# A change to a kernel

A Trainium2 kernel in raw Bass for eight cores. Each change is traced through the code before it is run; then its result is given, and at the end why.

## The inputs

From the reference program:

~~~python
kernel_name = 'mk_recurrent_d1_jaxref_2048_cbf732'
def setup_inputs(seed: int = 0):
    np.random.seed(seed)
    _w = jnp.asarray
    def _L0_attn_setup():
        import jax, jax.numpy as jnp
        import numpy as np
        D_MODEL = 2048
        NHEAD = 16
        LN_EPS = 1e-05
        key = jax.random.key(seed)
        ks = jax.random.split(key, 6)
        scale = 1.0 / np.sqrt(D_MODEL)
        return {'x': jax.random.normal(ks[0], (4, 4096, D_MODEL), dtype=jnp.float32), 'Wq': jax.random.normal(ks[1], (D_MODEL, D_MODEL), dtype=jnp.float32) * scale, 'Wv': jax.random.normal(ks[2], (D_MODEL, D_MODEL), dtype=jnp.float32) * scale, 'Wg': jax.random.normal(ks[3], (D_MODEL, D_MODEL), dtype=jnp.float32) * scale, 'Wo': jax.random.normal(ks[4], (D_MODEL, D_MODEL), dtype=jnp.float32) * scale, 'beta': jnp.full((NHEAD,), -0.2, dtype=jnp.float32), 'ln_g': jnp.ones((D_MODEL,), dtype=jnp.float32), 'ln_b': jnp.zeros((D_MODEL,), dtype=jnp.float32)}
    _L0_attn_in = _L0_attn_setup()
    def _L0_ffn_setup():
        import jax, jax.numpy as jnp
        import numpy as np
        DIM = 2048
        INNER = 4 * DIM
        EPS = 1e-05
        def simple_rms_norm(x):
            d = x.shape[-1]
            n = jnp.linalg.norm(x, axis=-1, keepdims=True)
            return x / jnp.maximum(n, 1e-12) * jnp.sqrt(jnp.asarray(d, x.dtype))
        def activation_quant(x):
            scale = 127.0 / jnp.clip(jnp.max(jnp.abs(x), axis=-1, keepdims=True), EPS)
            return jnp.clip(jnp.round(x * scale), -128, 127) / scale
        def weight_quant(w):
            scale = 1.0 / jnp.clip(jnp.mean(jnp.abs(w)), EPS)
            return jnp.clip(jnp.round(w * scale), -1, 1) / scale
        def ste(x, q):
            return x + jax.lax.stop_gradient(q - x)
        def bitlinear158(x, w):
            xn = simple_rms_norm(x)
            xq = ste(xn, activation_quant(xn))
            wq = ste(w, weight_quant(w))
            return jnp.einsum('bsi,oi->bso', xq, wq)
        key = jax.random.key(seed)
        k1, k2, k3 = jax.random.split(key, 3)
        x = jax.random.normal(k1, (4, 2048, DIM), dtype=jnp.float32)
        w1 = jax.random.normal(k2, (INNER, DIM), dtype=jnp.float32) * DIM ** (-0.5)
        w2 = jax.random.normal(k3, (DIM, INNER), dtype=jnp.float32) * INNER ** (-0.5)
        return {'x': x, 'w1': w1, 'w2': w2}
    _L0_ffn_in = _L0_ffn_setup()
    _d = {
        "L0_attn_x": _L0_attn_in["x"],
        "L0_attn_Wq": _L0_attn_in["Wq"],
        "L0_attn_Wv": _L0_attn_in["Wv"],
        "L0_attn_Wg": _L0_attn_in["Wg"],
        "L0_attn_Wo": _L0_attn_in["Wo"],
        "L0_attn_beta": _L0_attn_in["beta"],
        "L0_attn_ln_g": _L0_attn_in["ln_g"],
        "L0_attn_ln_b": _L0_attn_in["ln_b"],
        "L0_ffn_w1": _L0_ffn_in["w1"],
        "L0_ffn_w2": _L0_ffn_in["w2"],
    }
    _x0 = _d["L0_attn_x"]
    _d["L0_attn_x"] = jax.random.normal(jax.random.fold_in(jax.random.key(seed), 1), (2, 16384, 2048), dtype=_x0.dtype)
    del _x0
    return _d
~~~

## The kernel

This version passes the check below. Parts that the changes do not touch are left out, as marked.

~~~python
import numpy as np
import ml_dtypes
import concourse.bass as bass
import concourse.mybir as mybir
from concourse.bass_utils import run_bass_kernel_spmd
from contextlib import ExitStack
F32 = mybir.dt.float32
BF16 = mybir.dt.bfloat16
FP8 = mybir.dt.float8e4
I32 = mybir.dt.int32
AF = mybir.ActivationFunctionType
ALU = mybir.AluOpType
AX = mybir.AxisListType
D = 2048
INNER = 8192
NCORE = 8
TOK = 4096
PREF = 12288
NPT = PREF // 128
NT = 512
LN_EPS = 1e-5
SQD = 45.254833995939045
SQI = 90.50966799187809
Q, GV, GG, GO = 0, 1, 2, 3
# ... lines 25 to 33 left out
        self.sem, self.n, self.table = sem, 0, table
    def up(self, *name, k=1):
        self.n += k
        if name:
            self.table[name] = self.n
        return k
    def mark(self, *name):
        self.table[name] = self.n
    def at(self, *name):
        return self.table.get(name, 1)
# ... lines 44 to 47 left out
def abs_share(st, s):
    if st == 0:
        return [ABS_BASE[0] + g for g in share(ABS_SHARE[0], s - 48, 16)] if s >= 48 else []
    return [ABS_BASE[st] + g for g in share(ABS_SHARE[st], s)]
PREF_HOME = [0, 1, 2, 3, 0, 1, 2, 3, 0, 1, 2, 4, 0, 1, 2, 4, 0, 1, 4, 0, 1, 4, 0, 1]
def slot_step(k):
    return 16 + (k - 12) * 30 // 12
def slot_at(s):
    return [k for k in range(12, 25) if slot_step(k) == s]
# ... lines 57 to 66 stand in the diff
    return share(QUANT_SHARE[st], s)
# ... lines 68 to 97 left out
    for qd, first in ((6, 8), (7, 24)):
# ... lines 99 to 113 left out
def _program(nc, tables):
    def dt(name, shape, dtyp, kind):
        return nc.dram_tensor(name, shape, dtyp, kind=kind).ap()
    x_d = dt("xr", [TOK, D], F32, "ExternalInput")
    xT_d = dt("xT", [8, 16, 128, NT], F32, "ExternalInput")
# ... lines 119 to 133 left out
    with ExitStack() as ctx:
        base = (nc.sbuf_base + 63) // 64 * 64
        spot = [0]
        def at(name, width, dtyp, off):
            return nc.alloc_sbuf_tensor_at(name, [128, width], dtyp, offset=base + off)
        OX, OY, ORING, OZ = 0, 65536, 131072, 147456
        OXT, OROW, OMACC, OBG, OQST, OP, OSM = 163840, 172032, 176128, 178176, 194560, 198656, 206848
        xn = at("xn", 32768, BF16, OX)
# ... lines 142 to 145 left out
        xs = [at(f"xs{i}", 2048, F32, OZ + 8192 * i if i < 2 else OY + 8192 * (i - 2)) for i in range(4)]
        xt = [at(f"xt{i}", 512, F32, OXT + 2048 * i) for i in range(4)]
# ... lines 148 to 159 stand in the diff
        St = [at(f"St{i}", 512, F32, OP + 2048 * i) for i in range(2)]
        sqt = [at(f"sqt{i}", 512, F32, OP + 4096 + 2048 * i) for i in range(2)]
        gate = [at(f"gate{i}", 512, BF16, OP + 1024 * i) for i in range(4)]
# ... lines 163 to 165 left out
        xq = [at(f"xq{i}", 8192, BF16, OX + 16384 * i) for i in range(2)]
# ... lines 167 to 189 left out
        def small(name, width, dtyp=F32):
            size = {F32: 4, BF16: 2}[dtyp]
            t = at(name, width, dtyp, OSM + spot[0])
            spot[0] += (width * size + 31) // 32 * 32
            return t
        ident = small("identsb", 128)
# ... lines 196 to 207 left out
        MEAN = small("MEAN", 32)
        VAR = small("VAR", 32)
        RS = small("RS", 32)
# ... lines 211 to 219 stand in the diff
        pln = [small(f"pln{i}", 4) for i in range(2)]
        pbias = [small(f"pbias{i}", 4) for i in range(2)]
        psx = [small(f"psx{i}", 4) for i in range(2)]
        ptm = small("ptm", 4)
        expc = [small(f"expc{i}", 64) for i in range(2)]
        BASE = [small(f"BASE{i}", 64, BF16) for i in range(2)]
# ... lines 226 to 230 left out
        ps = [ctx.enter_context(nc.psum_tensor(f"ps{i}", [128, 512], F32)) for i in range(8)]
        def tally(name):
            return Tally(ctx.enter_context(nc.semaphore(name)), tables.setdefault(name, {}))
        T = tally("t_done")
        V = tally("v_done")
        S = tally("s_done")
        CL = tally("consts_loaded")
        XS = [tally(f"x_loaded{i}") for i in range(4)]
        XT = [tally(f"xt_loaded{i}") for i in range(4)]
        XP = [tally(f"xq_loaded{i}") for i in range(4)]
        P = tally("p_done")
# ... lines 242 to 252 left out
        def xn_at(c, n):
            return xn[:, 2048 * c + 512 * n:2048 * c + 512 * n + 512]
# ... lines 255 to 281 left out
            return w2_d[(i - 64) // 2, :, 2048 * (i % 2) + 1024 * hh:2048 * (i % 2) + 1024 * hh + 1024]
# ... lines 283 to 320 stand in the diff
                    b.wait_ge(T.sem, T.at("pz", 22))
                elif g < 260:
# ... lines 323 to 329 left out
            def load_pair(j):
                if j >= 2:
# ... lines 332 to 347 stand in the diff
            for st in (GV, GG, GO):
                for s in range(64):
# ... lines 350 to 363 stand in the diff
                        load_pair(QUANT_BASE[st] + j)
# ... lines 365 to 401 left out
        def pool(b):
# ... lines 403 to 407 left out
            def load_pref(g):
                old = home_before(g)
# ... lines 410 to 425 stand in the diff
                if c == 0:
                    b.tensor_copy(tok(sumy, n), y_at(c, n)).then_inc(P.sem, P.up("sumy", hf, s))
                else:
                    b.wait_ge(P.sem, P.at("sumy", hf, s - 4))
                    b.tensor_tensor(tok(sumy, n), tok(sumy, n), y_at(c, n), ALU.add).then_inc(P.sem, P.up("sumy", hf, s))
            def add_square(hf, s):
# ... lines 432 to 435 left out
                b.tensor_tensor(tok(sumq, n), tok(sumq, n), sqt[s % 2][:, :], ALU.add).then_inc(P.sem, P.up("sumq", hf, s))
            b.wait_ge(XS[3].sem, XS[3].at("x", 3))
            load_pref(0)
            for c in range(4):
# ... lines 440 to 450 stand in the diff
                for k in slot_at(s):
                    if 13 <= k < 22:
                        load_pref(k + 2)
# ... lines 454 to 457 left out
            for k in range(16, 128):
# ... lines 459 to 461 left out
                if st == GV:
                    for s in range(4 * c, 4 * c + 4):
                        add_sum(hf, s)
# ... lines 465 to 474 stand in the diff
# ... lines 475 to 479 left out
                b.wait_ge(S.sem, S.at("xq", i - 4))
                b.dma_start(out=xt[i % 4][:, :], in_=xT_d[blk, c]).then_inc(XP[i % 4].sem, XP[i % 4].up("xt", i, k=16))
# ... lines 482 to 491 left out
                    b.wait_ge(T.sem, T.at("up", 0, 63))
# ... lines 493 to 575 left out
        def vector(b):
            def own():
                b.wait_ge(V.sem, V.n)
# ... lines 579 to 670 stand in the diff
# ... lines 671 to 699 left out
            def pref_part(k, q):
                if q == 0:
                    if k > 0:
                        pref_var(k - 1)
                    if k < 24:
                        pref_expc(k)
                elif q == 1:
                    if k > 0:
                        pref_bias(k - 1)
                    if k < 24:
                        pref_stats(k, 0)
                elif q == 3 and k < 24:
                    pref_stats(k, 1)
# ... lines 713 to 717 left out
            def q_chunk(blk, c):
                i = 128 + 16 * blk + c
                X = XT[i % 4] if blk < 2 else XP[i % 4]
                b.wait_ge(X.sem, X.at("xt", i))
                own()
# ... lines 723 to 748 stand in the diff
                    pref_part(k, q)
# ... lines 750 to 775 left out
            for hf in range(2):
                if hf == 1:
# ... lines 778 to 783 left out
                    b.tensor_scalar(wcol[:, 2:4], ps[4][:, 0:2], 1.0 / (INNER * D), 1e-5, ALU.mult, ALU.max
                                    ).then_inc(V.sem, V.up("wmean"))
                    own()
# ... lines 787 to 793 stand in the diff
# ... lines 794 to 798 left out
                    b.wait_ge(T.sem, T.at("mm", hf, GV, s))
                    b.wait_ge(S.sem, S.at("ev", hf, Q, 63))
# ... lines 801 to 826 left out
                    b.tensor_scalar(tok(sumq, n), tok(sumq, n), 0.0, None, ALU.max).then_inc(V.sem, V.up("yvar", hf, n))
                def gated(s):
                    c1, n1 = divmod(s, 4)
                    b.wait_ge(S.sem, S.at("ev", hf, GG, s))
# ... lines 831 to 833 left out
                for s, (c, n) in enumerate(steps(hf, GG)):
# ... lines 835 to 842 left out
                    b.scalar_tensor_tensor(nrmt[s % 2][:, :], nrmt[s % 2][:, :], lng[:, c:c + 1], tok(sumq, n),
                                           ALU.mult, ALU.mult).then_inc(V.sem, V.up("nrm2", hf, s))
                    if hf == 1:
                        quant_share(GG, s)
# ... lines 847 to 862 stand in the diff
# ... lines 863 to 870 left out
                b.wait_ge(T.sem, T.at("up", blk, ic))
# ... lines 872 to 883 left out
                    b.tensor_copy(hmax[p][:, :], hsq[i % 2][:, :]).then_inc(V.sem, V.up("acc", blk, ic))
                else:
                    b.tensor_tensor(hmax[p][:, :], hmax[p][:, :], hsq[i % 2][:, :], ALU.max
                                    ).then_inc(V.sem, V.up("acc", blk, ic))
                if blk > 0 and ic == 0:
                    b.tensor_copy(hsum[p][:, :], hsq[i % 2][:, :]).then_inc(V.sem, V.up("acc", blk, ic))
                elif blk > 0:
                    b.tensor_tensor(hsum[p][:, :], hsum[p][:, :], hsq[i % 2][:, :], ALU.add
                                    ).then_inc(V.sem, V.up("acc", blk, ic))
# ... lines 893 to 1073 left out
        def scalar(b):
            def own():
                b.wait_ge(S.sem, S.n)
            b.wait_ge(CL.sem, CL.at("all"))
            b.activation(lam[:, :], beta[:, :], AF.Sigmoid).then_inc(S.sem, S.up())
            own()
# ... lines 1080 to 1100 stand in the diff
                if q == 0 and g >= 2:
# ... lines 1102 to 1120 left out
            def pref_part(k, q):
                if q == 0 and k > 0:
                    pref_ln(k - 1)
                elif q == 1 and k > 0:
                    pref_base(k - 1)
                if k < 24:
                    pref_pass(k, q)
            def evac(hf, st, s, c, n, bank):
                b.wait_ge(T.sem, T.at("mm", hf, st, s))
# ... lines 1130 to 1135 stand in the diff
                        b.wait_ge(V.sem, V.at("yg", hf, s - 4))
                    elif s == 0:
                        b.wait_ge(V.sem, V.at("kept", hf, 15))
                    b.activation(gate[s % 4][:, :], ps[bank][:, :], AF.Silu).then_inc(S.sem, S.up("ev", hf, st, s))
                else:
                    if n == 0 and c >= 2:
                        b.wait_ge(SS[c % 2].sem, SS[c % 2].at("s", hf, c - 2))
                    elif n == 0:
                        b.wait_ge(V.sem, V.at("yg", hf, 63))
                    b.activation(sst[c % 2][:, 512 * n:512 * n + 512], ps[bank][:, :], AF.Copy
                                 ).then_inc(S.sem, S.up("ev", hf, st, s))
# ... lines 1147 to 1151 left out
            def quant_scale(st, s, n=64):
                for j in (quant_steps(st, s) if n == 64 else share(QUANT_SHARE[st], s, n)):
                    j += QUANT_BASE[st]
                    for g in (256 + 2 * j, 257 + 2 * j):
                        b.wait_ge(BG[g % 4].sem, BG[g % 4].at("bg", g))
                        if g == 256:
                            b.wait_ge(V.sem, V.at("wscale"))
# ... lines 1159 to 1177 stand in the diff
            pref_part(12, 2)
# ... lines 1179 to 1185 stand in the diff
                for k in slot_at(s):
# ... lines 1187 to 1197 left out
            def q_conv(blk, c):
                i = 128 + 16 * blk + c
                b.wait_ge(V.sem, V.at("xqi", i))
                if blk < 2 and c == 0:
                    b.wait_ge(T.sem, T.at("mm", 1, GG, 63))
                b.activation(xq[blk % 2][:, 512 * c:512 * c + 512], xti[i % 4][:, :], AF.Copy
                             ).then_inc(S.sem, S.up("xq", i))
            for hf in range(2):
# ... lines 1206 to 1212 stand in the diff
                for s, (c, n) in enumerate(steps(hf, GV)):
                    b.wait_ge(V.sem, V.at("y", hf, s))
                    if s >= 6:
                        b.wait_ge(P.sem, P.at("sumq", hf, s - 2))
# ... lines 1217 to 1226 left out
                for s, (c, n) in enumerate(steps(hf, GG)):
                    evac(hf, GG, s, c, n, s % 4)
                    if s == 3:
                        for k in range(4):
                            b.wait_ge(V.sem, V.at("yvar", hf, k))
                            b.activation(tok(sumq, k), tok(sumq, k), AF.Ln, bias=eps).then_inc(S.sem, S.up())
                            own()
                            b.activation(tok(sumq, k), tok(sumq, k), AF.Exp, scale=-0.5).then_inc(S.sem, S.up("yrs", hf, k))
                    if hf == 0:
                        absmean(GG, s)
# ... lines 1237 to 1252 stand in the diff
                            k = (s - 5) // 2
# ... lines 1254 to 1261 left out
                    b.wait_ge(V.sem, V.at("acc", (i - 2) // 64, (i - 2) % 64))
# ... lines 1263 to 1324 left out
        def tensor(b):
            b.wait_ge(CL.sem, CL.at("all"))
            b.wait_ge(V.sem, V.at("init"))
            def spread(bank, src, n):
                for m in range(4):
# ... lines 1330 to 1347 stand in the diff
                    i = 4 * g + jj
                    for k in range(4):
                        mm = b.matmul(ps[4 + k][0:16, :], BASE[g % 2][:, 16 * jj:16 * jj + 16],
                                      pref(i)[0][:, 512 * k:512 * k + 512], start=(i == 0), stop=(i == NPT - 1))
                    mm.then_inc(T.sem, T.up("pt", i))
                T.mark("pz", g)
            def project(hf, st, s, c, n, bank):
                r = ring_attn(hf, st, c)
                src = y_at if st == GO else xn_at
                b.wait_ge(RG[r % 4].sem, RG[r % 4].at("w", r))
                for dc in range(16):
                    mm = b.matmul(ps[bank][:, :], wr[r % 4][:, 128 * dc:128 * dc + 128], src(dc, n),
                                  start=(dc == 0), stop=(dc == 15))
                mm.then_inc(T.sem, T.up("mm", hf, st, s))
                if n == 3:
                    T.mark("blk", r)
            def q_rows(blk, banks):
                if blk == 1:
                    b.wait_ge(V.sem, V.at("qrow", 0, 2))
# ... lines 1367 to 1392 stand in the diff
                        pref_group(k - 2)
                if s == 47:
                    pref_group(23)
                b.wait_ge(S.sem, S.at("ev", 0, Q, s - 4 if s >= 20 else min(s - 2, 15)))
# ... lines 1397 to 1403 left out
            for hf in range(2):
                if hf == 1:
                    for s, (c, n) in enumerate(steps(1, Q)):
                        if s == 1:
# ... lines 1408 to 1416 stand in the diff
                    if s >= 4:
# ... lines 1418 to 1424 stand in the diff
                            b.wait_ge(V.sem, V.at("carry", c - 1))
                        for dc in range(16):
                            mm = b.matmul(ps[4][:, c:c + 1], wr[r % 4][:, 128 * dc:128 * dc + 128],
# ... lines 1428 to 1430 left out
                for s, (c, n) in enumerate(steps(hf, GG)):
                    if s >= 4:
                        b.wait_ge(S.sem, S.at("ev", hf, GG, s - 4))
# ... lines 1434 to 1441 left out
                    if s == 3:
                        for k in range(4):
                            b.wait_ge(P.sem, P.at("sumq", hf, 60 + k))
                            b.wait_ge(V.sem, V.at("ymean", hf, k))
                            b.matmul(ps[4 + k][:, :], ones[:, :], tok(sumq, k), start=True, stop=True
# ... lines 1447 to 1459 stand in the diff
# ... lines 1460 to 1468 left out
                    b.wait_ge(S.sem, S.at("ev", 1, GO, 60 + ic - EARLY))
# ... lines 1470 to 1484 left out
                    b.wait_ge(S.sem, S.at("xq", 128 + 16 * blk + 15))
# ... lines 1486 to 1488 left out
                mm.then_inc(T.sem, T.up("up", blk, ic))
# ... lines 1490 to 1543 left out
                b.wait_ge(V.sem, V.at("acc", blk, 63))
# ... lines 1545 to 1617 left out
        seq, t0 = k // 4, TOK * (k % 4)
        xc = np.ascontiguousarray(x[seq, t0:t0 + TOK])
# ... lines 1620 to 1634 left out
~~~

## The check

Each version is built for the chip and then run in the instruction-level simulator with its race detector on. The run must end, and the outputs must be finite and agree with the reference within bounds. A version can fail by a data race, a semaphore race, a deadlock, NaN or inf, wrong values, a read of memory that it has not written, or a refusal by the build. The simulator fills memory that was never written with NaN and refuses most reads of bytes that still belong to an earlier tile. The race detector takes semaphore waits and drains, with what follows from them, as order. Queue order serves between TensorE's matmuls and transposes, except in the row-tile case below; on another engine it does not order a compute instruction's write after an earlier compute instruction's read, whatever the distance. It also counts as data races, when nothing orders them, two engines on one PSUM bank and 32-partition quadrant, reads included; two matmuls from different row tiles of one tiling mode into one bank and quadrant; and two Pool instructions in which different Q7 cores both read or both write the same 16 partitions, the cores being counted from each operand's start partition. A wait on an engine's compute instruction covers its earlier compute instructions. Most reads of SBUF or PSUM bytes last written under another tensor's name are refused, padding included.

## Change 1, to the kernel above

~~~diff
--- before.py
+++ after.py
@@ -57,10 +57,8 @@
 def home_before(g):
     old = [i for i in range(g) if PREF_HOME[i] == PREF_HOME[g]]
     return old[-1] if old else -1
-def o0_step(i):
-    return 5 + i * 58 // 63
-def o0_chunks(s):
-    return [divmod(i + 64, 16) for i in range(64) if o0_step(i) == s]
+def turn_step(j):
+    return 6 + j * 53 // 15
 def quant_steps(st, s):
     if st == Q:
         return share(QUANT_SHARE[Q], s, 56) if s < 56 else []
@@ -148,12 +146,13 @@
         xti = [at(f"xti{i}", 512, I32, OXT + 2048 * i) for i in range(4)]
         meanb = at("meanb", 512, F32, OROW)
         rsb = at("rsb", 512, F32, OROW + 2048)
-        macc = [at("macc0", 512, F32, OMACC), at("macc1", 512, F32, OP + 4096)]
+        xnt = [at(f"xnt{i}", 2048, BF16, OXT + 4096 * i) for i in range(2)]
+        fx = at("fx", 192, F32, OMACC)
+        MX = at("MX", 32, F32, OMACC + 1024)
         bg = [at(f"bg{i}", 1024, F32, OBG + 4096 * i) for i in range(4)]
         bgi = [at(f"bgi{i}", 1024, I32, OBG + 4096 * i) for i in range(4)]
         pf = [[at(f"pf{h}{j}", 2048, BF16, home + 4096 * j) for j in range(4)]
               for h, home in enumerate((OBG, OY + 49152, OY + 32768, OY + 16384, OZ))]
-        xsq = [at(f"xsq{i}", 512, F32, OQST + 2048 * i) for i in range(2)]
         qst = [at(f"qst{i}", 2048, FP8, OQST + 2048 * i) for i in range(2)]
         junk = at("junk", 2048, BF16, OP)
         zb = at("zb", 2048, BF16, OP + 4096)
@@ -211,9 +210,9 @@
         AQ = small("AQ", 32)
         E1 = small("E1", 32)
         bst = small("bst", 24)
-        mv = small("mv", 8)
+        MV = small("MV", 64)
+        identb = small("identb", 128, BF16)
         lnv = small("lnv", 4)
-        fx = small("fx", 24)
         pbst = small("pbst", 24)
         pmv = small("pmv", 4)
         pvar = [small(f"pvar{i}", 4) for i in range(2)]
@@ -283,38 +282,34 @@
         def quant_dst(j):
             dst = wq1_d if j < 64 else wq2_d
             return dst[(j % 64) // 2, :, 2048 * (j % 2):2048 * (j % 2) + 2048]
-        def macc_of(n):
-            return macc[n % 2 if n < 4 else 0]
         def xs_at(i):
             return i if i < 4 else i % 2
         def pref(i):
             h = PREF_HOME[i // 4]
             return pf[h][i % 4], PF[h][i % 4]
+        def xn_turned(i, q):
+            t0 = 512 * (i // 4 % 4) + 128 * (i % 4)
+            return xn[:, 8192 * q:8192 * q + 8192].rearrange("p (c t) -> p c t", c=4)[:, :, t0:t0 + 128]
+        def turn_bank(i, q):
+            return (2 if i < 16 else 6) + q % 2
         def wide(col):
             return col.broadcast_to([128, 128])
         def sync(b):
-            def load_x(n, m):
-                i = 4 * n + m
-                if n == 4 and m < 2:
+            def load_x(i):
+                if i in (16, 17):
                     b.wait_ge(V.sem, V.at("yg", 0, 63))
                 elif i >= 4:
-                    b.wait_ge(V.sem, V.at("xst", i - 4 if i < 6 else i - 2))
-                r = 512 * n + 128 * m
+                    b.wait_ge(V.sem, V.at("xmx", i - 4 if i < 6 else i - 2))
+                    b.wait_ge(S.sem, S.at("xnt", i - 4 if i < 6 else i - 2))
                 k = xs_at(i)
-                b.dma_start(out=xs[k][:, :], in_=x_d[r:r + 128, :]).then_inc(XS[k].sem, XS[k].up("x", i, k=16))
-            def load_xt(n, c):
-                i = 16 * n + c
-                if i >= 4:
-                    b.wait_ge(P.sem, P.at("xn", i - 4))
-                    b.wait_ge(S.sem, S.at("xsq", i - 4))
-                b.dma_start(out=xt[i % 4][:, :], in_=xT_d[n, c]).then_inc(XT[i % 4].sem, XT[i % 4].up("xt", i, k=16))
+                b.dma_start(out=xs[k][:, :], in_=x_d[128 * i:128 * i + 128, :]).then_inc(XS[k].sem, XS[k].up("x", i, k=16))
             def load_xq(blk, c):
                 i = 128 + 16 * blk + c
                 if i < 132:
-                    b.wait_ge(P.sem, P.at("xn", i - 4))
+                    b.wait_ge(T.sem, T.at("xtr", 31, 3))
                 else:
                     b.wait_ge(V.sem, V.at("xqi", i - 4))
-                b.wait_ge(S.sem, S.at("xq", i - 4) if i >= 132 else S.at("xsq", i - 4))
+                    b.wait_ge(S.sem, S.at("xq", i - 4))
                 b.dma_start(out=xt[i % 4][:, :], in_=xT_d[blk, c]).then_inc(XT[i % 4].sem, XT[i % 4].up("xt", i, k=16))
             def load_bg(g, k):
                 if g < 4:
@@ -332,16 +327,13 @@
                     store_quant(j - 2)
                 for hh in range(2):
                     load_bg(256 + 2 * j + hh, 2 * j + hh)
-            for m in range(4):
-                load_x(0, m)
+            for i in range(4):
+                load_x(i)
             for dst, src in ((ident, ident_i), (iota, iota_i), (beta, beta_i), (lng, lng_i), (lnb, lnb_i)):
                 b.dma_start(out=dst[:, :], in_=src).then_inc(CL.sem, CL.up(k=16))
             b.dma_start(out=id16[0:16, :], in_=id16_i).then_inc(CL.sem, CL.up("all", k=16))
-            for n in range(4):
-                for c in range(16):
-                    load_xt(n, c)
-                    if n < 3 and c in (1, 2, 5, 8):
-                        load_x(n + 1, (1, 2, 5, 8).index(c))
+            for i in range(4, 16):
+                load_x(i)
             for s in range(48, 64):
                 for g in abs_share(0, s):
                     load_bg(g, g)
@@ -350,14 +342,12 @@
                     for g in abs_share(st, s):
                         load_bg(g, g)
                     if st == GO:
-                        if s < 4:
-                            load_x(4, s)
-                            load_xt(4, s)
-                        for n, c in o0_chunks(s):
-                            if (n, c) < (7, 12):
-                                load_xt(n + (c + 4) // 16, (c + 4) % 16)
-                            if n < 7 and c in (1, 2, 5, 8):
-                                load_x(n + 1, (1, 2, 5, 8).index(c))
+                        if s == 6:
+                            load_x(16)
+                            load_x(17)
+                        for j in range(14):
+                            if turn_step(j) + 8 == s:
+                                load_x(18 + j)
             for st in range(4):
                 for s in range(64):
                     for j in quant_steps(st, s):
@@ -410,16 +400,11 @@
                 if old >= 0:
                     b.wait_ge(T.sem, T.at("pz", old))
                 elif PREF_HOME[g] == 4:
-                    b.wait_ge(V.sem, V.at("xst", 15))
+                    b.wait_ge(V.sem, V.at("xmx", 15))
+                    b.wait_ge(S.sem, S.at("xnt", 15))
                 for i in range(4 * g, 4 * g + 4):
                     t, sem = pref(i)
                     b.dma_start(out=t[:, :], in_=xp_d[128 * i:128 * i + 128, :]).then_inc(sem.sem, sem.up("p", i, k=16))
-            def x_norm(n, c):
-                i = 16 * n + c
-                b.wait_ge(V.sem, V.at("xc", i))
-                if n >= 4 and c == 0:
-                    b.wait_ge(T.sem, T.at("mm", 0, GG, 60 + n - 4))
-                b.tensor_tensor(xn_at(c, n % 4), xt[i % 4][:, :], rsb[:, :], ALU.mult).then_inc(P.sem, P.up("xn", i))
             def add_sum(hf, s):
                 c, n = divmod(s, 4)
                 b.wait_ge(V.sem, V.at("y", hf, s))
@@ -440,11 +425,8 @@
                 load_w(0, Q, c)
             for g in range(1, 4):
                 load_pref(g)
-            for n in range(4):
-                for c in range(16):
-                    x_norm(n, c)
-                    if c in (4, 9, 14) and n + c > 4:
-                        load_pref(3 * n + c // 5 + 3)
+            for g in range(4, 15):
+                load_pref(g)
             for c in range(4, 8):
                 load_w(0, Q, c)
             for s in range(16, 64):
@@ -465,10 +447,6 @@
                         if c > 0:
                             add_square(hf, s)
                 if st == GO:
-                    if hf == 0:
-                        for s in range(4 * c, 4 * c + 4):
-                            for xnn, xc in o0_chunks(s):
-                                x_norm(xnn, xc)
                     b.wait_ge(S.sem, S.at("ev", hf, GO, 4 * c + 3))
                     b.dma_start(out=s_d[hf, c], in_=sst[c % 2][:, :]
                                 ).then_inc(SS[c % 2].sem, SS[c % 2].up("s", hf, c, k=16))
@@ -579,92 +557,62 @@
             b.memset(ones[:, :], 1.0).then_inc(V.sem, V.up())
             b.memset(cons[:, 0:1], LN_EPS).then_inc(V.sem, V.up())
             b.memset(cons[:, 1:2], 0.0).then_inc(V.sem, V.up("init"))
-            def x_sub(n, m):
-                i = 4 * n + m
-                h = xs_at(i)
-                b.wait_ge(XS[h].sem, XS[h].at("x", i))
-                own()
-                for k in range(4):
-                    b.bn_stats(bst[:, 6 * k:6 * k + 6], xs[h][:, 512 * k:512 * k + 512]
-                               ).then_inc(V.sem, V.up("xst", i))
-                own()
-                b.bn_aggr(mv[:, 2 * m:2 * m + 2], bst[:, :]).then_inc(V.sem, V.up())
-                if m == 3:
-                    own()
-                    b.tensor_copy(MEAN[:, 4 * n:4 * n + 4], mv[:, 0:8:2]).then_inc(V.sem, V.up())
-                    own()
-                    b.tensor_copy(VAR[:, 4 * n:4 * n + 4], mv[:, 1:8:2]).then_inc(V.sem, V.up("xvar", n))
-            def x_rows(n, banks):
-                b.wait_ge(T.sem, T.at("bmean", n))
-                own()
-                b.tensor_copy(meanb[:, :], ps[banks[0]][:, :]).then_inc(V.sem, V.up("meanb", n))
-                b.wait_ge(T.sem, T.at("brs", n))
-                if n > 0:
-                    b.wait_ge(P.sem, P.at("xn", 16 * n - 1))
-                own()
-                b.tensor_copy(rsb[:, :], ps[banks[1]][:, :]).then_inc(V.sem, V.up("rsb", n))
-            def x_max(n, c):
-                i = 16 * n + c
-                b.wait_ge(S.sem, S.at("xsq", i))
-                own()
-                acc = macc_of(n)
-                if c == 0 and n > 4:
-                    b.wait_ge(T.sem, T.at("mtr", n - 1))
-                if c == 0:
-                    b.tensor_copy(acc[:, :], xsq[i % 2][:, :]).then_inc(V.sem, V.up("xmax", i))
-                else:
-                    b.tensor_tensor(acc[:, :], acc[:, :], xsq[i % 2][:, :], ALU.max).then_inc(V.sem, V.up("xmax", i))
-            def x_chunk(n, c):
-                i = 16 * n + c
-                t = xt[i % 4]
-                b.wait_ge(XT[i % 4].sem, XT[i % 4].at("xt", i))
-                own()
-                b.tensor_tensor(t[:, :], t[:, :], meanb[:, :], ALU.subtract).then_inc(V.sem, V.up("xc", i))
-                if c > 0:
-                    x_max(n, c - 1)
-                if c == 15:
-                    x_max(n, c)
-            def refine(f):
-                own()
-                b.reciprocal(f[:, 16:24], f[:, 8:16]).then_inc(V.sem, V.up())
-                own()
-                b.scalar_tensor_tensor(f[:, 16:24], f[:, 0:8], 0.5, f[:, 16:24], ALU.mult, ALU.mult).then_inc(V.sem, V.up())
-                own()
-                b.scalar_tensor_tensor(f[:, 8:16], f[:, 8:16], 0.5, f[:, 16:24], ALU.mult, ALU.add).then_inc(V.sem, V.up())
-            def x_final(n, bank):
-                cc = slice(4 * n, 4 * n + 4)
-                b.wait_ge(T.sem, T.at("mtr", n))
-                own()
-                b.reduce_max(fx[:, 0:4], ps[bank][:, :].rearrange("p (m f) -> p m f", m=4), AX.X
-                             ).then_inc(V.sem, V.up("xmx", n))
-                b.tensor_tensor(fx[:, 4:8], RS[:, cc], RS[:, cc], ALU.mult).then_inc(V.sem, V.up())
-                own()
-                b.scalar_tensor_tensor(fx[:, 4:8], VAR[:, cc], float(D), fx[:, 4:8], ALU.mult, ALU.mult
+            def x_tile(i):
+                k = xs_at(i)
+                b.wait_ge(XS[k].sem, XS[k].at("x", i))
+                own()
+                for q in range(4):
+                    b.bn_stats(bst[:, 6 * q:6 * q + 6], xs[k][:, 512 * q:512 * q + 512]).then_inc(V.sem, V.up())
+                own()
+                b.bn_aggr(MV[:, 2 * i:2 * i + 2], bst[:, :]).then_inc(V.sem, V.up("xvar", i))
+                own()
+                b.tensor_scalar(xs[k][:, :], xs[k][:, :], MV[:, 2 * i:2 * i + 1], None, ALU.subtract
+                                ).then_inc(V.sem, V.up("xc", i))
+                own()
+                b.reduce_max(MX[:, i:i + 1], xs[k][:, :], AX.X, apply_absolute_value=True).then_inc(V.sem, V.up("xmx", i))
+            def refine(f, k=8):
+                own()
+                b.reciprocal(f[:, 2 * k:3 * k], f[:, k:2 * k]).then_inc(V.sem, V.up())
+                own()
+                b.scalar_tensor_tensor(f[:, 2 * k:3 * k], f[:, 0:k], 0.5, f[:, 2 * k:3 * k], ALU.mult, ALU.mult
                                        ).then_inc(V.sem, V.up())
                 own()
-                b.tensor_scalar(fx[:, 0:8], fx[:, 0:8], 1e-34, None, ALU.max).then_inc(V.sem, V.up("xn2", n))
-                b.wait_ge(S.sem, S.at("xnrm", n))
-                refine(fx)
-                own()
-                b.tensor_scalar(fx[:, 12:16], fx[:, 12:16], 1e-12, None, ALU.max).then_inc(V.sem, V.up())
-                own()
-                b.reciprocal(fx[:, 16:20], fx[:, 12:16]).then_inc(V.sem, V.up())
-                own()
-                b.tensor_scalar(fx[:, 16:20], fx[:, 16:20], SQD, None, ALU.mult).then_inc(V.sem, V.up())
-                own()
-                b.tensor_tensor(fx[:, 20:24], fx[:, 8:12], RS[:, cc], ALU.mult).then_inc(V.sem, V.up())
-                own()
-                b.tensor_tensor(fx[:, 20:24], fx[:, 20:24], fx[:, 16:20], ALU.mult).then_inc(V.sem, V.up())
-                own()
-                b.tensor_scalar(fx[:, 20:24], fx[:, 20:24], 1e-5, None, ALU.max).then_inc(V.sem, V.up())
-                own()
-                b.reciprocal(fx[:, 0:4], fx[:, 20:24]).then_inc(V.sem, V.up())
-                b.tensor_scalar(E1[:, cc], fx[:, 20:24], 1.0 / 127.0, None, ALU.mult).then_inc(V.sem, V.up())
-                own()
-                b.scalar_tensor_tensor(fx[:, 0:4], fx[:, 16:20], 127.0, fx[:, 0:4], ALU.mult, ALU.mult
+                b.scalar_tensor_tensor(f[:, k:2 * k], f[:, k:2 * k], 0.5, f[:, 2 * k:3 * k], ALU.mult, ALU.add
                                        ).then_inc(V.sem, V.up())
-                own()
-                b.tensor_tensor(AQ[:, cc], fx[:, 0:4], RS[:, cc], ALU.mult).then_inc(V.sem, V.up("xfin", n))
+            def x_final():
+                own()
+                b.tensor_copy(MEAN[:, :], MV[:, 0:64:2]).then_inc(V.sem, V.up())
+                b.tensor_copy(VAR[:, :], MV[:, 1:64:2]).then_inc(V.sem, V.up())
+                b.tensor_tensor(fx[:, 0:32], MX[:, :], MX[:, :], ALU.mult).then_inc(V.sem, V.up())
+                b.wait_ge(S.sem, S.at("xrs", 31))
+                b.tensor_tensor(fx[:, 32:64], RS[:, :], RS[:, :], ALU.mult).then_inc(V.sem, V.up())
+                own()
+                b.scalar_tensor_tensor(fx[:, 32:64], VAR[:, :], float(D), fx[:, 32:64], ALU.mult, ALU.mult
+                                       ).then_inc(V.sem, V.up())
+                own()
+                b.tensor_scalar(fx[:, 0:64], fx[:, 0:64], 1e-34, None, ALU.max).then_inc(V.sem, V.up("xn2"))
+                b.wait_ge(S.sem, S.at("xnrm"))
+                refine(fx, 64)
+                own()
+                b.tensor_scalar(fx[:, 96:128], fx[:, 96:128], 1e-12, None, ALU.max).then_inc(V.sem, V.up())
+                own()
+                b.reciprocal(fx[:, 128:160], fx[:, 96:128]).then_inc(V.sem, V.up())
+                own()
+                b.tensor_scalar(fx[:, 128:160], fx[:, 128:160], SQD, None, ALU.mult).then_inc(V.sem, V.up())
+                own()
+                b.tensor_tensor(fx[:, 160:192], fx[:, 64:96], RS[:, :], ALU.mult).then_inc(V.sem, V.up())
+                own()
+                b.tensor_tensor(fx[:, 160:192], fx[:, 160:192], fx[:, 128:160], ALU.mult).then_inc(V.sem, V.up())
+                own()
+                b.tensor_scalar(fx[:, 160:192], fx[:, 160:192], 1e-5, None, ALU.max).then_inc(V.sem, V.up())
+                own()
+                b.reciprocal(fx[:, 0:32], fx[:, 160:192]).then_inc(V.sem, V.up())
+                b.tensor_scalar(E1[:, :], fx[:, 160:192], 1.0 / 127.0, None, ALU.mult).then_inc(V.sem, V.up())
+                own()
+                b.scalar_tensor_tensor(fx[:, 0:32], fx[:, 128:160], 127.0, fx[:, 0:32], ALU.mult, ALU.mult
+                                       ).then_inc(V.sem, V.up())
+                own()
+                b.tensor_tensor(AQ[:, :], fx[:, 0:32], RS[:, :], ALU.mult).then_inc(V.sem, V.up("xfin"))
             def pref_expc(g):
                 p = g % 2
                 if g >= 2:
@@ -723,26 +671,21 @@
                 b.tensor_tensor(xt[i % 4][:, :], xt[i % 4][:, :], meanb[:, :], ALU.subtract).then_inc(V.sem, V.up())
                 own()
                 b.tensor_tensor(xti[i % 4][:, :], xt[i % 4][:, :], rsb[:, :], ALU.mult).then_inc(V.sem, V.up("xqi", i))
-            for m in range(4):
-                x_sub(0, m)
+            x_tile(0)
             b.wait_ge(CL.sem, CL.at("all"))
             b.wait_ge(S.sem, S.at("lnl"))
             b.tensor_scalar(lnl[:, :], lnl[:, :], -1e4, None, ALU.max).then_inc(V.sem, V.up())
             own()
             b.tensor_scalar(expb[:, :], lnl[:, :], iota[:, 0:1], None, ALU.mult).then_inc(V.sem, V.up())
-            for n in range(4):
-                x_rows(n, (2, 3))
-                for c in range(16):
-                    x_chunk(n, c)
-                    if n < 3 and c in (1, 4, 7, 10):
-                        x_sub(n + 1, (1, 4, 7, 10).index(c))
-                    if c < 15:
-                        pref_part(3 * n + c // 5, c % 5)
-                    if n > 0 and c == 8:
-                        x_final(n - 1, 2)
+            b.tensor_copy(identb[:, :], ident[:, :]).then_inc(V.sem, V.up("identb"))
+            for i in range(16):
+                n, m = divmod(i, 4)
+                if i > 0:
+                    x_tile(i)
+                for p in range(4 * m, min(4 * m + 4, 15)):
+                    pref_part(3 * n + p // 5, p % 5)
             pref_part(12, 0)
             pref_part(12, 1)
-            x_final(3, 2)
             pref_part(12, 3)
             for k in range(13, 25):
                 for q in (0, 1, 3):
@@ -787,7 +730,7 @@
                     b.reciprocal(wcol[:, 4:6], wcol[:, 2:4]).then_inc(V.sem, V.up("wscale"))
                     for s in range(64):
                         if s == 0:
-                            x_final(7, 5)
+                            x_final()
                             own()
                             b.tensor_scalar(E1[:, :], E1[:, :], wcol[:, 2:3], None, ALU.mult).then_inc(V.sem, V.up("e1"))
                         quant_share(Q, s)
@@ -847,16 +790,8 @@
                 gated(63)
                 for s in range(64):
                     if hf == 0:
-                        if s < 4:
-                            x_sub(4, s)
-                        for n, c in o0_chunks(s):
-                            if c == 0:
-                                x_rows(n, (6, 7))
-                            x_chunk(n, c)
-                            if n > 4 and c == 3:
-                                x_final(n - 1, 5)
-                            if n < 7 and c in (1, 4, 7, 10):
-                                x_sub(n + 1, (1, 4, 7, 10).index(c))
+                        if s % 4 == 0:
+                            x_tile(16 + s // 4)
                     else:
                         if s in (3, 36):
                             q_rows(s // 32, (5, 6, 7))
@@ -1080,21 +1015,28 @@
             b.activation(lnl[:, :], lam[:, :], AF.Ln).then_inc(S.sem, S.up("lnl"))
             b.wait_ge(V.sem, V.at("init"))
             eps = cons[:, 0:1]
-            def x_rs(n):
-                b.wait_ge(V.sem, V.at("xvar", n))
-                own()
-                b.activation(lnv[:, :], VAR[:, 4 * n:4 * n + 4], AF.Ln, bias=eps).then_inc(S.sem, S.up())
-                own()
-                b.activation(RS[:, 4 * n:4 * n + 4], lnv[:, :], AF.Exp, scale=-0.5).then_inc(S.sem, S.up("xrs", n))
-            def x_nrm(n):
-                b.wait_ge(V.sem, V.at("xn2", n))
-                b.activation(fx[:, 8:16], fx[:, 0:8], AF.Sqrt).then_inc(S.sem, S.up("xnrm", n))
-            def x_sq(n, c):
-                i = 16 * n + c
+            def x_rs(i):
+                b.wait_ge(V.sem, V.at("xvar", i))
+                own()
+                b.activation(lnv[:, 0:1], MV[:, 2 * i + 1:2 * i + 2], AF.Ln, bias=eps).then_inc(S.sem, S.up())
+                own()
+                b.activation(RS[:, i:i + 1], lnv[:, 0:1], AF.Exp, scale=-0.5).then_inc(S.sem, S.up("xrs", i))
+            def x_nt(i):
                 b.wait_ge(V.sem, V.at("xc", i))
                 if i >= 2:
-                    b.wait_ge(V.sem, V.at("xmax", i - 2))
-                b.activation(xsq[i % 2][:, :], xt[i % 4][:, :], AF.Square).then_inc(S.sem, S.up("xsq", i))
+                    b.wait_ge(T.sem, T.at("xtr", i - 2, 3))
+                b.wait_ge(S.sem, S.at("xrs", i))
+                b.activation(xnt[i % 2][:, :], xs[xs_at(i)][:, :], AF.Copy, scale=RS[:, i:i + 1]
+                             ).then_inc(S.sem, S.up("xnt", i))
+            def x_ev(i, q):
+                b.wait_ge(T.sem, T.at("xtr", i, q))
+                if i == 16 and q == 0:
+                    b.wait_ge(T.sem, T.at("mm", 0, GG, 63))
+                b.activation(xn_turned(i, q), ps[turn_bank(i, q)][:, :].rearrange("p (c t) -> p c t", c=4), AF.Copy
+                             ).then_inc(S.sem, S.up("xev", i, q))
+            def x_nrm():
+                b.wait_ge(V.sem, V.at("xn2"))
+                b.activation(fx[:, 64:128], fx[:, 0:64], AF.Sqrt).then_inc(S.sem, S.up("xnrm"))
             def pref_pass(g, q):
                 jj = q // 2
                 t, sem = pref(4 * g + 2 + jj)
@@ -1130,6 +1072,8 @@
                 if st == Q:
                     if hf == 1 and s == 0:
                         b.wait_ge(T.sem, T.at("mm", 0, GO, 63))
+                    elif s == 0:
+                        b.wait_ge(V.sem, V.at("xmx", 3))
                     b.activation(y_at(c, n), ps[bank][:, :], AF.Copy).then_inc(S.sem, S.up("ev", hf, st, s))
                 elif st == GG:
                     if s >= 4:
@@ -1159,19 +1103,23 @@
                         b.activation(bgi[g % 4][:, :], bg[g % 4][:, :], AF.Copy,
                                      scale=wcol[:, 4:5] if j < 64 else wcol[:, 5:6]).then_inc(S.sem, S.up("qs", g))
             order = q0_steps()
-            x_rs(0)
-            for n in range(4):
-                for c in range(16):
-                    x_sq(n, c)
-                    if c < 15 and c % 5 < 4:
-                        pref_part(3 * n + c // 5, c % 5)
-                    if n > 0 and c in (2, 4, 6, 8):
-                        s = 4 * (n - 1) + (2, 4, 6, 8).index(c)
-                        evac(0, Q, s, order[s][0], order[s][1], s % 2)
-                    if n > 0 and c == 8:
-                        x_nrm(n - 1)
-                    if n < 3 and c == 11:
-                        x_rs(n + 1)
+            for i in range(16):
+                n, m = divmod(i, 4)
+                x_rs(i)
+                for p in range(4 * m, 4 * m + 4):
+                    if p < 15 and p % 5 < 4:
+                        pref_part(3 * n + p // 5, p % 5)
+                    if p % 4 == 0:
+                        x_nt(i)
+                    elif p % 4 == 1:
+                        x_ev(i, 0)
+                        x_ev(i, 1)
+                        if n > 0:
+                            s = i - 4
+                            evac(0, Q, s, order[s][0], order[s][1], s % 2)
+                    elif p % 4 == 2:
+                        x_ev(i, 2)
+                        x_ev(i, 3)
             pref_part(12, 0)
             pref_part(12, 1)
             evac(0, Q, 12, order[12][0], order[12][1], 0)
@@ -1179,7 +1127,6 @@
             evac(0, Q, 13, order[13][0], order[13][1], 1)
             pref_part(12, 3)
             evac(0, Q, 14, order[14][0], order[14][1], 0)
-            x_nrm(3)
             evac(0, Q, 15, order[15][0], order[15][1], 1)
             part = 4
             for s in range(16, 64):
@@ -1206,7 +1153,7 @@
                 if hf == 1:
                     for s, (c, n) in enumerate(steps(1, Q)):
                         if s == 2:
-                            x_nrm(7)
+                            x_nrm()
                         evac(1, Q, s, c, n, s % 4)
                         if s >= 2:
                             quant_scale(Q, s - 2)
@@ -1237,16 +1184,20 @@
                     else:
                         quant_scale(GG, s)
                 for s, (c, n) in enumerate(steps(hf, GO)):
+                    if hf == 0:
+                        for j in range(16):
+                            if turn_step(j) == s:
+                                x_rs(16 + j)
+                            if turn_step(j) + 1 == s:
+                                x_nt(16 + j)
+                            if turn_step(j) + 3 == s:
+                                x_ev(16 + j, 0)
+                                x_ev(16 + j, 1)
+                            if turn_step(j) + 4 == s:
+                                x_ev(16 + j, 2)
+                                x_ev(16 + j, 3)
                     evac(hf, GO, s, c, n, s % 4)
                     if hf == 0:
-                        if s == 4:
-                            x_rs(4)
-                        for xnn, xc in o0_chunks(s):
-                            x_sq(xnn, xc)
-                            if xnn > 4 and xc == 3:
-                                x_nrm(xnn - 1)
-                            if xnn < 7 and xc == 11:
-                                x_rs(xnn + 1)
                         absmean(GO, s)
                     else:
                         if s % 2 == 1 and s > 3:
@@ -1330,18 +1281,20 @@
                     mm = b.matmul(ps[bank][:, 128 * m:128 * m + 128], wide(src[:, 4 * n + m:4 * n + m + 1]), ident[:, :],
                                   start=True, stop=True)
                 return mm
-            def x_rows(n, banks):
-                b.wait_ge(S.sem, S.at("xrs", n))
-                if n > 0:
-                    b.wait_ge(V.sem, V.at("rsb", n - 1))
-                spread(banks[0], MEAN, n).then_inc(T.sem, T.up("bmean", n))
-                spread(banks[1], RS, n).then_inc(T.sem, T.up("brs", n))
-            def x_maxes(n, bank):
-                b.wait_ge(V.sem, V.at("xmax", 16 * n + 15))
-                for m in range(4):
-                    mm = b.matmul(ps[bank][:, 128 * m:128 * m + 128], macc_of(n)[:, 128 * m:128 * m + 128], ident[:, :],
-                                  start=True, stop=True)
-                mm.then_inc(T.sem, T.up("mtr", n))
+            def x_turn(i, q):
+                if q == 0:
+                    b.wait_ge(S.sem, S.at("xnt", i))
+                if q >= 2:
+                    b.wait_ge(S.sem, S.at("xev", i, q - 2))
+                elif i == 16:
+                    b.wait_ge(V.sem, V.at("yvar", 0, 3))
+                elif i > 0:
+                    b.wait_ge(S.sem, S.at("xev", i - 1, q + 2))
+                for j in range(4):
+                    c = 4 * q + j
+                    mm = b.matmul(ps[turn_bank(i, q)][:, 128 * j:128 * j + 128], xnt[i % 2][:, 128 * c:128 * c + 128],
+                                  identb[:, :], start=True, stop=True)
+                mm.then_inc(T.sem, T.up("xtr", i, q))
             def pref_group(g):
                 b.wait_ge(S.sem, S.at("base", g))
                 for jj in range(4):
@@ -1367,26 +1320,25 @@
                 for src, bank, k in ((MEAN, banks[0], 0), (AQ, banks[1], 1), (E1, banks[2], 2)):
                     spread(bank, src, blk).then_inc(T.sem, T.up("qrow", blk, k))
             order = q0_steps()
-            x_rows(0, (2, 3))
-            for n in range(4):
-                for g in range(max(3 * n - 1, 0), 3 * n + 2):
-                    pref_group(g)
-                if n < 3:
-                    if n > 0:
-                        b.wait_ge(V.sem, V.at("xmx", n - 1))
-                    x_rows(n + 1, (2, 3))
-                for s in range(4 * n, 4 * n + 4):
-                    if s >= 2:
-                        b.wait_ge(S.sem, S.at("ev", 0, Q, s - 2))
-                    b.wait_ge(P.sem, P.at("xn", 16 * n + 15))
-                    project(0, Q, s, order[s][0], order[s][1], s % 2)
-                    if s == 4 * n + 1:
-                        if n < 3:
-                            b.wait_ge(V.sem, V.at("meanb", n + 1))
-                        else:
-                            b.wait_ge(V.sem, V.at("xmx", 2))
-                        x_maxes(n, 2)
-            b.wait_ge(V.sem, V.at("xmx", 3))
+            def first(s):
+                n = s // 4
+                if s >= 2:
+                    b.wait_ge(S.sem, S.at("ev", 0, Q, s - 2))
+                b.wait_ge(S.sem, S.at("xev", 4 * n + 3, 3))
+                project(0, Q, s, order[s][0], order[s][1], s % 2)
+            b.wait_ge(V.sem, V.at("identb"))
+            for i in range(16):
+                n, m = divmod(i, 4)
+                x_turn(i, 0)
+                x_turn(i, 1)
+                if n > 0:
+                    first(i - 4)
+                x_turn(i, 2)
+                x_turn(i, 3)
+                if m < 3 and 3 * n - 1 + m >= 0:
+                    pref_group(3 * n - 1 + m)
+            for s in range(12, 16):
+                first(s)
             for s in range(16, 64):
                 for k in slot_at(s):
                     if k > 12:
@@ -1408,9 +1360,8 @@
                             b.wait_ge(V.sem, V.at("wtot"))
                             b.matmul(ps[4][:, 0:2], ones[:, :], wcol[:, 0:2], start=True, stop=True
                                      ).then_inc(T.sem, T.up("wtot"))
-                            x_maxes(7, 5)
                         b.wait_ge(S.sem, S.at("ev", 1, Q, s - 4) if s >= 4 else S.at("ev", 0, GO, 60 + s))
-                        b.wait_ge(P.sem, P.at("xn", 16 * (4 + n) + 15))
+                        b.wait_ge(S.sem, S.at("xev", 16 + 4 * n + 3, 3))
                         project(1, Q, s, c, n, s % 4)
                 for s, (c, n) in enumerate(steps(hf, GV)):
                     r = ring_attn(hf, GV, c)
@@ -1418,7 +1369,6 @@
                         b.wait_ge(V.sem, V.at("scan", hf, s - 4))
                     else:
                         b.wait_ge(S.sem, S.at("ev", hf, Q, 63))
-                        b.wait_ge(V.sem, V.at("xmx", 3 if hf == 0 else 7))
                     if hf == 0 and n == 0:
                         b.wait_ge(RG[r % 4].sem, RG[r % 4].at("w", r))
                         if c > 0:
@@ -1447,13 +1397,13 @@
                                      ).then_inc(T.sem, T.up("ymsq", hf, k))
                 for s, (c, n) in enumerate(steps(hf, GO)):
                     if hf == 0:
-                        if s == 5:
-                            x_rows(4, (6, 7))
-                        for xnn, xc in o0_chunks(s):
-                            if xnn > 4 and xc == 0:
-                                x_maxes(xnn - 1, 5)
-                            if xnn < 7 and xc == 15:
-                                x_rows(xnn + 1, (6, 7))
+                        for j in range(16):
+                            if turn_step(j) + 3 == s:
+                                x_turn(16 + j, 0)
+                                x_turn(16 + j, 1)
+                            if turn_step(j) + 4 == s:
+                                x_turn(16 + j, 2)
+                                x_turn(16 + j, 3)
                     elif s in (2, 34):
                         q_rows(s // 32, (5, 6, 7))
                     b.wait_ge(S.sem, S.at("ev", hf, GO, s - 4) if s >= 4 else S.at("ev", hf, GG, 60 + s))
~~~

### Trace

1. Inventory, in diff order.
 - `o0_step`/`o0_chunks` give way to `turn_step(j) = 6 + j*53//15`.
 - `macc` and `xsq` go; `xnt[2]` (bf16, OXT, 4096 bytes each), `fx` and `MX` (OMACC) come. `mv` and the small `fx` become `MV` and `identb`.
 - Sync: `load_x(i)` by tile; the early `load_xt` goes; `load_xq` waits for `xtr 31 3`.
 - Pool: `load_pref` for home 4 now waits for V `xmx 15` and S `xnt 15`; `x_norm` goes; groups 4 to 14 load in one run.
 - Vector: `x_tile`, a single `x_final`, a new loop over 16 tiles with `pref_part` between, and GO tiles at s%4==0.
 - Scalar: `x_rs`, `x_nt`, `x_ev` and a new interleave.
 - Tensor: `x_turn` into banks 2/3, then 6/7; `first(s)`; `pref_group` after each of three tiles.

2. Bytes. `xnt` takes OXT to OXT+8192, which ends at OROW = 172032. `fx` is 192*4 = 768 bytes at OMACC and `MX` starts at OMACC+1024, so they are apart. The small area loses 32+96 bytes and gains 256+256, a growth of 384; its total cannot be formed.

3. Are the transposes correct? `xnt[:, 128c:128c+128]` is stationary and `identb` moving. The result is lhsT.T @ identity, giving feature by token in fp32 PSUM. `xn_turned(i, q)` is chunks 4q..4q+3 at `t0 = 512*(i//4%4)+128*(i%4)`, matching `xn[:, 2048*c+512*n...]`. Both sides are [128, 4, 128]. `identb` is written by Vector after the CL wait, and Tensor waits for V `identb`. Legal and ordered.

4. Banks 2 and 3. `x_turn(i, q<2)` waits for `xev(i-1, q+2)`, the previous reader of that bank; q>=2 waits for `xev(i, q-2)`. The later projection at s=18 waits for `ev 0 Q 15`, which on Scalar follows every `x_ev(15, *)`. For i=16, `yvar 0 3` stands after Vector's reads of the statistics banks. These close.

5. Do `evac(0,Q,0)` and the evacuations after it overwrite xs[2]/xs[3] at OY while Scalar's own `x_nt(2)`, `x_nt(3)` read them? Queue order would not serve here. `evac` waits for V `xmx 3`, and `x_rs(4)`, which precedes it, runs `own()`, a wait on all earlier Scalar increments including `xnt 3`. Closed.

6. xs slots on Sync. Tiles 0 to 3 use slots 0 to 3; later tiles use i%2. Tile 4 waits for `xmx 0`/`xnt 0`, tile 6 for `xmx 4`/`xnt 4`, tile 15 for `xmx 13`/`xnt 13`. The slot is free each time.

7. Pool's new run. Groups 4, 5, 6, 7 wait for pz 0, 1, 2, 3; groups 8, 9, 10 for pz 4, 5, 6. `PREF_HOME[11]` is the first 4 in the list, so `home_before(11)` is -1 and the branch `elif PREF_HOME[g] == 4` holds. Group 11 therefore waits for V `xmx 15` and S `xnt 15`, since xs[0] and xs[1] occupy OZ. No other line loads group 11.

8. When is group 11 needed on Vector? The loop is `x_tile(i)` and then `pref_part(3*n + p//5, p%5)` for p in `range(4*m, min(4*m+4, 15))`.
 - i=0: p = 0..3, parts (0,0) to (0,3); group 0 is loaded. Fine.
 - i=7 (n=1, m=3): p = 12..14, parts (5,2) to (5,4); group 5 needs pz 1, which Tensor issues at i=2. Fine.
 - i=14 (n=3, m=2): p = 8..11, parts (10,3), (10,4), (11,0), (11,1). Part (11,1) has q == 1 and k < 24, so it runs `pref_stats(11, 0)`, which reads group 11's tiles. The body is left out, but those tiles are filled by DMA on the PF semaphores that `pref(i)` returns, so a correct read has to wait for that load.
 `x_tile(15)`, the sole source of `xmx 15`, comes at i=15, after this part on the same in-order queue.

9. The same on Scalar. At i=14, p=10 gives `pref_part(11, 0)`, hence `pref_pass(11, 0)`, whose tile is `pref(46)`, in group 11. Its visible line fetches `t, sem = pref(4 * g + 2 + jj)`. `x_nt(15)`, the source of `xnt 15`, stands in the next trip. Scalar too waits for a load that needs Scalar's own later instruction.

10. Could another engine break the circle? Vector at part (11,1) needs PF of group 11; Pool's DMA of group 11 needs `xmx 15`; that needs Vector past part (11,1). Nothing else increments V up to that count. In the removed code the wait was `xst 15`, raised by `x_sub(3, 3)` at n=2, c=10, before any n=3 part, so group 11 could load in time. The move of tile 15 to the last trip and the stronger waits create the cycle. If the hidden reads had no wait, the outcome would be a race instead, but the returned `sem` speaks against that.

11. Tensor before that point: `pref_group(3*n - 1 + m)` at (n, m) needs `base`, made at p = 5m+1. That is p = 1, 6, 11 in tiles m = 0, 1, 2, the same trip on Scalar. No earlier hang.

12. GO stage, briefly. Tile 18+j loads on Sync at `turn_step(j)+8` and Scalar needs it at `turn_step(j+2)`, at least 7 steps after `turn_step(j)`. That depends on `ABS_SHARE`, which is left out. For `x_ev(16, 0)` the wait `mm 0 GG 63` guards `xn`. No certain fault here.

13. Weighing: the circle at trip i=14 holds on every schedule and is met before the GO stage. No race was found on the way to it. The forecast is a deadlock, with Vector and Scalar waiting for prefix group 11 and Pool waiting for tile 15.

Verdict before the run: it deadlocks (chance of passing: 4 in 100).

### Result

The version deadlocked.

~~~text
DeadlockException: Deadlock detected!
simulate(): machine quiescent with 5 timeline(s) still parked — deadlock:
  Core 0: PL waits for DVE, DVE waits for PL.
  Core 0: PL is stuck at I-3146 (EventSemaphore, just before kernel.py:407): v_done (Sem101) is 324 and must be >= 336. DVE I-6847 (BNStats, kernel.py:630) would add 1, but comes 2 instructions after I-6845, where DVE is stuck; 5844 more instructions would add to it.
  Core 0: DVE is stuck at I-6845 (EventSemaphore, just before kernel.py:630): pref_loaded40 (Sem133) is 0 and must be >= 16. PL I-3148 (DMACopy, kernel.py:407) would add 16, but comes 2 instructions after I-3146, where PL is stuck; 3 more instructions would add to it.
  Core 0: ACT is stuck at I-21094 (EventSemaphore, just before kernel.py:1048): pref_loaded42 (Sem135) is 0 and must be >= 16. PL I-3150 (DMACopy, kernel.py:407) would add 16, but comes 4 instructions after I-3146, where PL is stuck; 3 more instructions would add to it.
  Core 0: PE is stuck at I-31497 (EventSemaphore, just before kernel.py:1303): s_done (Sem102) is 211 and must be >= 218. ACT I-21096 (Activation, kernel.py:1048) would add 1, but comes 2 instructions after I-21094, where ACT is stuck; 4087 more instructions would add to it.
  Core 0: SP is stuck at I-262 (EventSemaphore, just before kernel.py:321): t_done (Sem100) is 111 and must be >= 202. PE I-31501 (Matmult, kernel.py:1303) would add 1, but comes 4 instructions after I-31497, where PE is stuck; 1642 more instructions would add to it.
~~~

## Trying a fix

Steps 8 to 10 found it: PL waits for v_done 336 before group 11's load; DVE waits for pref_loaded40 in that group, and ACT for pref_loaded42. A repair must put both `x_tile(15)` and `x_nt(15)` before the first use of group 11, since its home covers `xs[0]` and `xs[1]`.

~~~diff
--- before.py
+++ after.py
@@ -681,6 +681,8 @@
             for i in range(16):
                 n, m = divmod(i, 4)
-                if i > 0:
+                if 0 < i < 15:
                     x_tile(i)
+                if i == 14:
+                    x_tile(15)
                 for p in range(4 * m, min(4 * m + 4, 15)):
                     pref_part(3 * n + p // 5, p % 5)
@@ -1106,9 +1108,13 @@
             for i in range(16):
                 n, m = divmod(i, 4)
-                x_rs(i)
+                if i < 15:
+                    x_rs(i)
                 for p in range(4 * m, 4 * m + 4):
+                    if i == 14 and p == 10:
+                        x_rs(15)
+                        x_nt(15)
                     if p < 15 and p % 5 < 4:
                         pref_part(3 * n + p // 5, p % 5)
-                    if p % 4 == 0:
+                    if p % 4 == 0 and i < 15:
                         x_nt(i)
                     elif p % 4 == 1:
~~~

Tile 15's load needs only `xmx 13` and `xnt 13`, and `x_nt(15)` needs `xtr 13 3`; all stand before group 11. Pool's two waits can then end, and `base 10` still comes before Tensor's turn of tile 15. No bytes are added. The remaining risk is in what this fault hid: the GO stage, where tile loads share Sync with the `ABS_SHARE` loads. Chance of passing: 66 in 100.

The patched version passed the check.

The run confirms that with tile 15 ahead of group 11 the circle is gone. The patch cures the fault, though no run tested either hunk alone and the patched version was not run on a chip. "A repair must put both" is too strong: group 11's `PREF_HOME` entry is another place. Given up: Vector's parts (10,3) to (11,1) and Scalar's parts (11,0) and (11,1) now wait for tile 15's load.

## Why change 1 failed

The rule comes from the code and the message: a load may not wait for an instruction that its own consumer's queue reaches only after using the load. In the first kernel `x_sub(3, 3)` raised `xst 15` before part 11, which protected these lines.

A chip would hang too: the Trainium skill's page on PSUM calls the ScalarE and VectorE queues strict FIFO, and the waits are real semaphores.

The trace in hindsight. Steps 7 to 9 decided it, and the message names both halves.

Step 10 blames "The move of tile 15 to the last trip and the stronger waits", but the move suffices. A mark on the `bn_stats` of tile 15, like the old `xst 15`, would also come at i=15, after part (11,1).

Steps 8 and 10 rested on the left-out body of `pref_stats`, and step 9 on left-out lines of `pref_pass`; the message settles that both wait. The patched version keeps the GO stage as change 1 wrote it, and the simulator reported nothing on the doubt in step 12 about `ABS_SHARE`; order on a chip was not run.

To carry over. When work that frees a buffer is moved to a later trip of a loop, find the first load placed in that buffer and check that no engine consumes it ahead of the freeing instruction on its own queue, in an earlier trip or in the same one, or ahead of an instruction that the freeing one waits for.
